# A change to a kernel

A Trainium2 kernel in raw Bass. Each change is traced through the code before it is run; then its result is given, and at the end why.

## The inputs

From the reference program:

~~~python
kernel_name = 'mk_vit_tower_d1_tok_img1024_r4_5d6909'
~~~

The reference program's inputs, by name, type and shape:

~~~text
x: float32 [16, 3, 96, 96]
L0_tok_W: float32 [768, 256]
L0_tok_b: float32 [256]
L0_tok_class_token: float32 [1, 1, 256]
L0_tok_pos_emb: float32 [1, 37, 256]
L0_attn_w_qkv: float32 [256, 768]
L0_attn_w_o: float32 [256, 256]
L0_ffn_w_queries: float32 [256, 256]
L0_ffn_keys: float32 [4, 128, 2, 32]
L0_ffn_down_embed: float32 [4096, 256]
L0_ffn_up_embed: float32 [4096, 256]
L0_ffn_w_gate: float32 [512, 256]
L0_ffn_w_up: float32 [512, 256]
L0_ffn_w_down: float32 [256, 512]
~~~

## The kernel

This version passes the check below. Parts that the changes do not touch are left out, as marked.

~~~python
import concourse.bass as bass
from concourse import mybir
from contextlib import ExitStack
F32 = mybir.dt.float32
F16 = mybir.dt.float16
F32R = mybir.dt.float32r
BF16 = mybir.dt.bfloat16
U32 = mybir.dt.uint32
ALU = mybir.AluOpType
ACT = mybir.ActivationFunctionType
AX = mybir.AxisListType
B, CIN, IMG, PATCH = 16, 3, 96, 16
SIDE = IMG // PATCH
D = 256
S = SIDE * SIDE + 1
T = B * S
KC_TOK = CIN * PATCH * PATCH // 128
DC = D // 128
H, DK = 16, 16
QR = 32
RT = 128 // QR
HR = H // RT
PER = 111 // S
GROUPS = [(b, min(PER, B - b)) for b in range(0, B, PER)]
ROWS = PER * S
FULL = B // PER
LEFT = B - FULL * PER
PAIRS = H // 2
FH, NK, FN, TOPK = 4, 128, 32, 8
SLOTS = FH * TOPK
E = 4096
EX = E // NK
INTER = 512
IC = INTER // 128
Q = 4
TT = 32
TILES = -(-T // 128)
TP = TILES * 128
BANK = 512
HALF = T // 2
ACT_HEADS = (1, 2)
POOL_HEADS = (3,)
SEGS = [4, 4, 4, 4, 16]
ROUND = 8
RING = 4
SPLITS = 4
EPS = 1e-5
WSCALE = float(2 ** 14)
NEG = -1e30
C_ID = 0
C_COS = C_ID + 128
C_SIN = C_COS + S
C_CAUSAL = C_SIN + S
C_HEAD = C_CAUSAL + S
C_PAR = C_HEAD + HR
C_IOTA = C_PAR + 2 * DK
C_QUAD = C_IOTA + 128
C_ALL = C_QUAD + Q
def valid(j):
    return min(TT, (T - j * 128) // Q)
def vit_tower(nc, patches, w_tok, pos_rows, add_rows, w_qkv, w_o, wq_t, keys_bd, down_t, up_e,
              gate_t, up_t, wdown_t, consts, out):
    ctx = ExitStack()
    with ctx:
        def sb(name, shape, dt=F32):
            return ctx.enter_context(nc.sbuf_tensor(name, shape, dt))
        def sem(name):
            return ctx.enter_context(nc.semaphore(name))
        con = sb("con", [128, C_ALL])
        ident = con[:, C_ID:C_ID + 128]
        ident_h = sb("ident_h", [128, 128], BF16)
        causal_h = sb("causal_h", [128, S], BF16)
        slot_a_words = RING * 2 * Q * EX * ROUND // 2
        w_words = DC * D + 2 * FH * NK + 2 * TP
        late = sb("late", [128, max(slot_a_words, w_words)])
        A = late[:, 0:slot_a_words].bitcast(F16).rearrange("p (i c a x t) -> p i c a x t", i=RING, c=ROUND // 2, a=2 * Q, x=EX)
        w_at = [0]
        def late_part(*dims):
            width = dims[0] * dims[1]
            w_at[0] += width
            return late[:, w_at[0] - width:w_at[0]].rearrange("p (a b) -> p a b", a=dims[0])
        wqT = late_part(DC, D)
        keysBD = late_part(2, FH * NK).rearrange("p a (h k) -> p a h k", h=FH)
        qT = late_part(2, TP)
        downT = sb("downT", [128, IC, D])
        ue = sb("ue", [128, EX, D])
        rows = sb("rows", [128, TILES * D])
        hnT = rows[:, 0:DC * T].rearrange("p (k t) -> p k t", k=DC)
        resid = rows[:, :].rearrange("p (j d) -> p j d", j=TILES)
        actT = sb("actT", [128, IC, T])
        de = sb("de", [128, 2, DC, 256])
        de_hi = sb("de_hi", [128, SPLITS, DC, 256], F32R)
        de_lo = sb("de_lo", [128, SPLITS, DC, 256], F32R)
        gate_hi = sb("gate_hi", [128, DC, INTER], F32R)
        gate_lo = sb("gate_lo", [128, DC, INTER], F32R)
        hn_hi = sb("hn_hi", [128, DC, T], F32R)
        hn_lo = sb("hn_lo", [128, DC, T], F32R)
        big = sb("big", [128, EX * T])
        sil = big[:, :].rearrange("p (e t) -> p e t", e=EX)
        at = 0
        def part(width):
            nonlocal at
            at += width
            assert at <= EX * T
            return big[:, at - width:at]
        tok_words = KC_TOK * (T + D)
        early = part(max(tok_words, 2 * B * HR * S))
        patchT = early[:, 0:KC_TOK * T].rearrange("p (k t) -> p k t", k=KC_TOK)
        wtok = early[:, KC_TOK * T:tok_words].rearrange("p (k n) -> p k n", k=KC_TOK)
        kexp = early[:, 0:2 * B * HR * S].rearrange("p (a b h s) -> p a b h s", a=2, b=B, h=HR)
        slot_words = max(14 * D, RING * ROUND * 128 // 2)
        slots_base = nc.sbuf_base
        slots = sb("slots", [128, slot_words])
        slots_h = slots[:, :].bitcast(F16)
        R = slots_h[:, 0:RING * ROUND * 128].rearrange("p (i c y t) -> p i c y t", i=RING, c=ROUND // 2, y=128)
# ... lines 116 to 131 left out
        pT = part(2 * PAIRS * ROWS).rearrange("p (g c r) -> p g c r", g=2, c=PAIRS)
        rot_at = at - 2 * H * S - 2 * PAIRS * ROWS
        rot = big[:, rot_at:rot_at + 4 * T].rearrange("p (i t) -> p i t", i=4)
        oT = part(2 * 2 * ROWS).rearrange("p (g a r) -> p g a r", g=2, a=2)
# ... lines 136 to 140 left out
        red = sb("red", [128, 3, H])
        top = sb("top", [128, 2, FH, TOPK])
        topi = sb("topi", [128, 2, FH, TOPK], U32)
        topf = sb("topf", [128, 2, FH, TOPK])
        cand = sb("cand", [128, FH, TOPK, TOPK])
        best = sb("best", [128, FH, TOPK])
        besti = sb("besti", [128, FH, TOPK], U32)
        sel = sb("sel", [128, 2, FH, TOPK], U32)
        self_ = sb("self_", [128, 2, FH, TOPK])
        pick = sb("pick", [128, 2, FH, TOPK])
        oneh = sb("oneh", [128, FH, TOPK, TOPK])
        iota_rep = sb("iota_rep", [128, 128, 2], F16)
        over = sb("over", [128, FH, TOPK])
        ex = sb("ex", [128, TILES, FH, TOPK])
        den = sb("den", [128, TILES, FH])
        pack = sb("pack", [128, TILES, 4, SLOTS], F16)
        packT = sb("packT", [128, TILES, 4, TT], F16)
        eqx = sb("eqx", [128, ROUND // 2, EX, 2], F16)
        wsel = sb("wsel", [128, TILES, TT // 2, 2, Q, 2], F16)
        fin = xn
        sg = slots[:, 6 * D:6 * D + T]
        kT = slots[:, 0:DC * T].rearrange("p (a t) -> p a t", a=DC)
        ps = ctx.enter_context(nc.psum_tensor("ps", [128, 8, 512], F32))
        def flat(bank, width):
            return ps[:, bank:bank + 2, :].rearrange("p a c -> p (a c)")[:, 0:width]
        def halves(tile):
            return tile.rearrange("p (a t) -> p a t", a=2)
        h_dram = nc.dram_tensor("h_scratch", (T, D), F32, kind="Internal").ap()
        ld_con, ld_pos = sem("ld_con"), sem("ld_pos")
        ld_x = [sem(f"ld_x{k}") for k in range(KC_TOK)]
        ld_wtok = [sem(f"ld_wtok{k}") for k in range(KC_TOK)]
        ld_qkv, ld_wo, ld_nat, ld_ue = sem("ld_qkv"), sem("ld_wo"), sem("ld_nat"), sem("ld_ue")
        ld_de = [sem("ld_de0"), sem("ld_de1")]
        ld_res, st_h = sem("ld_res"), sem("st_h")
        st_out = [sem("st_out0"), sem("st_out1")]
        var_ready, rstd_ready = sem("var_ready"), sem("rstd_ready")
        dve_chain, pool_chain = sem("dve_chain"), sem("pool_chain")
        s_const, s_zero = sem("s_const"), sem("s_zero")
        ld_gate, ld_upw, ld_down = sem("ld_gate"), sem("ld_upw"), sem("ld_down")
        act_gated, gated_lo = sem("act_gated"), sem("gated_lo")
        pe_emb, xn_ready, pe_xn, xnT_ready = sem("pe_emb"), sem("xn_ready"), sem("pe_xn"), sem("xnT_ready")
        kexp_pool, q_ready, pe_qk, rope_done, kT_ready, kexp_dve, kexp_act = (
            sem("kexp_pool"), sem("q_ready"), sem("pe_qk"), sem("rope_done"), sem("kT_ready"), sem("kexp_dve"), sem("kexp_act"))
        pe_vT, vT_ready, pe_v, v_dve, v_act = sem("pe_vT"), sem("vT_ready"), sem("pe_v"), sem("v_dve"), sem("v_act")
# ... lines 185 to 187 left out
        hn_ready, pe_hn, hnT_ready, hn_lo_ready, h_ready = (
            sem("hn_ready"), sem("pe_hn"), sem("hnT_ready"), sem("hn_lo_ready"), sem("h_ready"))
        pe_q, qT_ready, pe_sim, sim_read = sem("pe_q"), sem("qT_ready"), sem("pe_sim"), sem("sim_read")
        pe_gate, pe_gu, gate_act, gu_done = (
            sem("pe_gate"), sem("pe_gu"), sem("gate_act"), sem("gu_done"))
# ... lines 193 to 195 left out
        pe_p, g_ready, pe_out, fin_ready = sem("pe_p"), sem("g_ready"), sem("pe_out"), sem("fin_ready")
        rounds = [(j, t0, min(ROUND, valid(j) - t0)) for j in range(TILES) for t0 in range(0, valid(j), ROUND)]
        NG = len(GROUPS)
        NG_BANKS = 6
        def load_experts(queue, e2, slot):
            queue.dma_start(de[:, slot, :, :],
                            down_t[:, e2 * 256:(e2 + 1) * 256].rearrange("(k p) n -> p k n", p=128)
                            ).then_inc(ld_de[slot], 16)
        block = ctx.enter_context(nc.Block())
        @block.sync
        def _(sp):
            for k in range(KC_TOK):
                sp.dma_start(patchT[:, k, :], patches[k * 128:(k + 1) * 128, :]).then_inc(ld_x[k], 16)
            sp.dma_start(posful[:, :], pos_rows).then_inc(ld_pos, 16)
            sp.dma_start(addend[:, :], add_rows).then_inc(ld_pos, 16)
            sp.dma_start(wqkv[:, :, :], w_qkv.rearrange("(k p) n -> p k n", p=128)).then_inc(ld_qkv, 16)
            sp.dma_start(wo[:, :, :], w_o.rearrange("(k p) n -> p k n", p=128)).then_inc(ld_wo, 16)
            sp.dma_start(wqT, wq_t.rearrange("(k p) n -> p k n", p=128)).then_inc(ld_nat, 16)
            sp.dma_start(keysBD.rearrange("p a h k -> p a (h k)"), keys_bd.rearrange("a p n -> p a n")).then_inc(ld_nat, 16)
            for e2 in range(2):
                load_experts(sp, e2, e2)
            sp.dma_start(downT[:, :, :], wdown_t.rearrange("(c p) n -> p c n", p=128)).then_inc(ld_down, 16)
            sp.wait_ge(pe_v, B // 2)
            sp.dma_start(gate_raw, gate_t.rearrange("(k p) n -> p k n", p=128)).then_inc(ld_gate, 16)
            sp.dma_start(up_raw, up_t.rearrange("(k p) n -> p k n", p=128)).then_inc(ld_upw, 16)
            for gi, (b0, n) in enumerate(GROUPS):
                sp.wait_ge(h_ready, gi + 1)
                sp.dma_start(h_dram[b0 * S:(b0 + n) * S, :], h[0:n * S, gi, :]).then_inc(st_h, 16)
            up_v = up_e.rearrange("(e p) n -> p e n", p=128)
            w = EX // 4
            def load_up(c):
                sp.wait_ge(pe_wo, NG)
                sp.dma_start(ue[:, c * w:(c + 1) * w, :], up_v[:, c * w:(c + 1) * w, :]).then_inc(ld_ue, 16)
            for e2 in range(2, EX // 2):
                sp.wait_ge(split_ready, 2 * (e2 - 1))
                load_experts(sp, e2, e2 % 2)
                if e2 % 4 == 1:
                    load_up(e2 // 4 - 1)
            load_up(3)
            sp.wait_ge(st_h, 16 * NG)
            sp.wait_ge(pe_s, EX)
            for j in range(TILES):
                r = Q * valid(j)
                sp.dma_start(resid[0:r, j, :], h_dram[j * 128:j * 128 + r, :]).then_inc(ld_res, 16)
            for j in range(TILES):
                r = Q * valid(j)
                sp.wait_ge(fin_ready, j + 1)
                sp.dma_start(out[j * 128:j * 128 + r, :], fin[0:r, j % 2, :]).then_inc(st_out[j % 2], 16)
            for i in range(2):
                sp.wait_ge(st_out[i], 16 * len(range(i, TILES, 2)))
        @block.gpsimd
        def _(pool):
            nc.gpsimd.memset(nhalf[:, :], -0.5).then_inc(pool_chain, 1)
            nc.gpsimd.memset(qpad, 0.0).then_inc(s_zero, 1)
            nc.gpsimd.memset(qT[:, :, (TILES - 1) * 128:TP], 0.0).then_inc(s_zero, 1)
            def rstd(i, gi):
                r = GROUPS[gi][1] * S
                pool.wait_ge(var_ready, i + 1)
                nc.gpsimd.tensor_scalar(veps[0:r, :], mv[0:r, 1:2], EPS, None, ALU.add).then_inc(pool_chain, 1)
                pool.wait_ge(pool_chain, i + 2)
                nc.gpsimd.tensor_tensor(rs[0:r, :], veps[0:r, :], nhalf[0:r, :], ALU.pow).then_inc(rstd_ready, 1)
            for gi in range(NG):
                rstd(gi, gi)
            for a in range(2):
                pool.wait_ge(kT_ready, a + 1)
                for hh in POOL_HEADS:
                    head = con[:, C_HEAD + hh:C_HEAD + hh + 1].unsqueeze(2).broadcast_to([128, B, S])
                    nc.gpsimd.tensor_tensor(kexp[:, a, :, hh, :], kT[:, a, :].rearrange("p (b s) -> p b s", s=S),
                                            head, ALU.mult).then_inc(kexp_pool, 1)
            for i in range(EX // 2):
# ... lines 266 to 276 left out
        def _(act):
            for k in range(KC_TOK):
                act.dma_start(wtok[:, k, :], w_tok[k * 128:(k + 1) * 128, :]).then_inc(ld_wtok[k], 16)
            act.dma_start(con[:, :], consts[:, :]).then_inc(ld_con, 16)
            act.wait_ge(ld_con, 16)
# ... lines 282 to 285 left out
            def xn_copy(gi):
                b0, n = GROUPS[gi]
                act.wait_ge(pe_xn, gi + 1)
                r = n * S
                nc.scalar.copy(xnT[:, :, b0 * S:b0 * S + r],
                               ps[:, 6 + gi % 2, 0:2 * r].rearrange("p (k t) -> p k t", k=2)).then_inc(xnT_ready, 1)
            for gi in range(NG):
                xn_copy(gi)
            def gated_copy(u):
                if u == 0:
                    act.wait_ge(ld_gate, 16)
                if u == 2:
                    act.wait_ge(ld_upw, 16)
                src, dst = ((gate_raw, gate_hi), (up_raw, up_hi))[u // 2]
                nc.scalar.copy(dst[:, u % 2, :], src[:, u % 2, :]).then_inc(act_gated, 1)
            def spread(a):
                act.wait_ge(kT_ready, a + 1)
                for hh in ACT_HEADS:
                    nc.scalar.mul(kexp[:, a, :, hh, :], kT[:, a, :].rearrange("p (b s) -> p b s", s=S),
                                  con[:, C_HEAD + hh:C_HEAD + hh + 1]).then_inc(kexp_act, 1)
            for c in range(DC):
                act.wait_ge(pe_vT, c + 1)
# ... lines 308 to 312 left out
            def values(u):
                act.wait_ge(pe_v, u + 1)
                for e in range(2):
                    nc.scalar.mul(
                        vblk[0:2 * S, 2 * u:2 * u + 2, :].rearrange("p b (c e d) -> p (b c) e d", e=2, d=DK)[:, :, e],
                        ps[0:2 * S, 4 + u % 4, :].rearrange("p (c e d) -> p c e d", e=2, d=DK)[:, :, e],
                        con[0:2 * S, C_PAR + e * DK:C_PAR + e * DK + 1]).then_inc(v_act, 1)
            def exponentials(gi):
                r = GROUPS[gi][1] * S
                act.wait_ge(sc_sub, gi + 1)
                nc.scalar.activation(pr[0:r, gi % 2], pr[0:r, gi % 2], ACT.Exp,
                                     scale=DK ** -0.5).then_inc(exp_done, 1)
            def hn_copy(gi):
                b0, n = GROUPS[gi]
                r = n * S
                act.wait_ge(pe_hn, gi + 1)
                for dst in (hnT, hn_hi):
                    nc.scalar.copy(dst[:, :, b0 * S:b0 * S + r],
                                   ps[:, 6, 256:256 + 2 * r].rearrange("p (k t) -> p k t", k=2)).then_inc(hnT_ready, 1)
# ... lines 332 to 360 left out
            for p in range(2):
                act.wait_ge(pe_q, p + 1)
                nc.scalar.copy(qT[:, p, 0:BANK], ps[:, 2 + 2 * p, :]).then_inc(qT_ready, 1)
                nc.scalar.copy(qT[:, p, BANK:TP].rearrange("p (q t) -> p q t", q=Q)[:, :, 0:valid(TILES - 1)],
                               ps[:, 3 + 2 * p, 0:T - BANK].rearrange("p (q t) -> p q t", q=Q)).then_inc(qT_ready, 1)
            e = 0
            act.wait_ge(st_h, 16 * NG)
            for j, seg in enumerate(SEGS):
                for i in range(seg):
                    if j == TILES - 1 and i == 5:
                        act.wait_ge(lg_ready, TILES)
                        nc.scalar.activation(ex[:, :, :, :], ex[:, :, :, :], ACT.Exp).then_inc(lg_exp, 1)
                    act.wait_ge(pe_s, e + 1)
# ... lines 374 to 381 left out
        def _(dve):
            counts, newest = {}, []
            def chain(ins, then=dve_chain):
                counts[then] = counts.get(then, 0) + 1
                ins.then_inc(then, 1)
                newest[:] = [(then, counts[then])]
            def behind():
                dve.wait_ge(*newest[0])
            norms = [0]
            def norm(rows, src, dst, then):
                norms[0] += 1
                behind()
                chain(nc.vector.bn_stats(stats[0:rows, :], src))
                behind()
                chain(nc.vector.bn_aggr(mv[0:rows, :], stats[0:rows, :]), var_ready)
                dve.wait_ge(rstd_ready, norms[0])
                behind()
                chain(nc.vector.tensor_scalar(dst, src, mv[0:rows, 0:1], rs[0:rows, :],
                                              ALU.subtract, ALU.mult), then)
            dve.wait_ge(ld_pos, 16 * 2)
            chain(nc.vector.tensor_tensor(posful[0:ROWS, :], posful[0:ROWS, :], addend[0:ROWS, :], ALU.add))
            for gi, (b0, n) in enumerate(GROUPS):
                r = n * S
                dve.wait_ge(pe_emb, gi + 1)
                behind()
                chain(nc.vector.tensor_tensor(h[0:r, gi, :], ps[0:r, gi, 0:D], posful[0:r, :], ALU.add))
                if gi >= 2:
                    dve.wait_ge(pe_xn, gi - 1)
                norm(r, h[0:r, gi, :], xn[0:r, gi % 2, :], xn_ready)
            cosb = con[:, C_COS:C_COS + S].unsqueeze(1).unsqueeze(1).broadcast_to([128, 2, B // 2, S])
            sinb = con[:, C_SIN:C_SIN + S].unsqueeze(1).unsqueeze(1).broadcast_to([128, 2, B // 2, S])
            def rotate(t):
                dve.wait_ge(pe_qk, t + 1)
                for i, (odd, table) in enumerate(((0, cosb), (1, sinb), (0, sinb), (1, cosb))):
                    src = ps[:, 4 * t + odd:4 * t + 4:2, 0:HALF].rearrange("p a (b s) -> p a b s", s=S)
                    behind()
                    chain(nc.vector.tensor_tensor(rot[:, i, :].rearrange("p (a b s) -> p a b s", a=2, s=S),
                                                  src, table, ALU.mult), rope_done if i == 3 else dve_chain)
                behind()
# ... lines 421 to 424 left out
            rotate(1)
            dve.wait_ge(s_zero, 1)
            for a, (i, op) in enumerate(sides):
                window = qpad[:, a, :].rearrange("p (i x) -> p i x", i=PER)[:, :, 0:FULL * ROWS]
# ... lines 429 to 441 left out
            def values(u):
                dve.wait_ge(pe_v, u + 1)
                chain(nc.vector.tensor_tensor(
                    vblk[0:2 * S, 2 * u:2 * u + 2, :].rearrange("p b (c d) -> p (b c) d", d=2 * DK),
                    ps[0:2 * S, 4 + u % 4, :].rearrange("p (c d) -> p c d", d=2 * DK), par, ALU.mult), v_dve)
            def softmax_front(gi):
                r = GROUPS[gi][1] * S
                dve.wait_ge(pe_sc, gi + 1)
                if gi >= 2:
                    dve.wait_ge(pe_pT, gi - 1)
                sc = ps[0:r, 0:RT, 0:HR * S].rearrange("p a (h s) -> p a h s", s=S)
                behind()
                chain(nc.vector.tensor_reduce(red[0:r, 0, :].rearrange("p (a h) -> p a h", a=RT), sc, AX.X, ALU.max))
                behind()
                chain(nc.vector.tensor_tensor(pr[0:r, gi % 2].rearrange("p (a h) s -> p a h s", a=RT), sc,
                                              red[0:r, 0, :].rearrange("p (a h) -> p a h", a=RT).unsqueeze(3)
                                              .broadcast_to([r, RT, HR, S]), ALU.subtract), sc_sub)
            def softmax_back(gi):
                r = GROUPS[gi][1] * S
                dve.wait_ge(exp_done, gi + 1)
                behind()
                chain(nc.vector.tensor_reduce(red[0:r, 1, :], pr[0:r, gi % 2], AX.X, ALU.add))
                behind()
                chain(nc.vector.reciprocal(red[0:r, 2, :], red[0:r, 1, :]))
                behind()
                chain(nc.vector.tensor_tensor(pr[0:r, gi % 2], pr[0:r, gi % 2],
                                              red[0:r, 2, :].unsqueeze(2).broadcast_to([r, H, S]), ALU.mult),
                      prob_ready)
            def hidden(gi):
                r = GROUPS[gi][1] * S
                dve.wait_ge(pe_wo, gi + 1)
                behind()
                chain(nc.vector.tensor_tensor(h[0:r, gi, :], ps[0:r, 7, 0:D], h[0:r, gi, :], ALU.add), h_ready)
                if gi >= 2:
                    dve.wait_ge(pe_hn, gi - 1)
                norm(r, h[0:r, gi, :], xn[0:r, gi % 2, :], hn_ready)
            def gated_rest(u):
                dve.wait_ge(act_gated, u + 1)
                raw, hi, lo = ((gate_raw, gate_hi, gate_lo), (up_raw, up_hi, up_lo))[u // 2]
                behind()
                chain(nc.vector.tensor_tensor(lo[:, u % 2, :], raw[:, u % 2, :], hi[:, u % 2, :].bitcast(F32),
                                              ALU.subtract), gated_lo)
# ... lines 484 to 495 left out
                    gated_rest(0)
                    gated_rest(1)
                hidden(gi - 1)
            hidden(NG - 1)
            gated_rest(2)
            gated_rest(3)
            for groups in (range(NG - 1), range(NG - 1, NG)):
                dve.wait_ge(hnT_ready, 2 * (groups.stop))
                cols = slice(groups.start * ROWS, min(T, groups.stop * ROWS))
                chain(nc.vector.tensor_tensor(hn_lo[:, :, cols], hnT[:, :, cols], hn_hi[:, :, cols].bitcast(F32),
                                              ALU.subtract), hn_lo_ready)
            iota8 = con[:, C_IOTA:C_IOTA + TOPK]
            def by_pairs(row):
                return row.rearrange("p (c t) -> p c t", t=2)
            def build_slots(i):
                j, t0, w = rounds[i]
                c = w // 2
                if i == 0:
                    dve.wait_ge(pe_sim, 2 * TILES)
                    dve.wait_ge(pe_gu, IC)
                if i >= RING:
                    dve.wait_ge(pe_p, i - RING + 1)
                s_i = i % RING
                behind()
                chain(nc.vector.tensor_tensor(eqx[:, 0:c], iota_rep[:, 0:EX, :].unsqueeze(1).broadcast_to([128, c, EX, 2]),
                                              by_pairs(packT[:, j, 0, t0:t0 + w]).unsqueeze(2)
                                              .broadcast_to([128, c, EX, 2]), ALU.is_equal))
                chain(nc.vector.tensor_tensor(R[:, s_i, 0:c], iota_rep[:, :, :].unsqueeze(1).broadcast_to([128, c, 128, 2]),
                                              by_pairs(packT[:, j, 1, t0:t0 + w]).unsqueeze(2)
                                              .broadcast_to([128, c, 128, 2]), ALU.is_equal))
                behind()
                chain(nc.vector.tensor_tensor(
                    A[:, s_i, 0:c],
                    eqx[:, 0:c].unsqueeze(2).broadcast_to([128, c, 2 * Q, EX, 2]),
                    wsel[:, j, t0 // 2:t0 // 2 + c].rearrange("p c a q t -> p c (a q) t").unsqueeze(3)
                    .broadcast_to([128, c, 2 * Q, EX, 2]), ALU.mult), slots_ready)
            for j in range(TILES):
                for p in range(2):
                    dve.wait_ge(pe_sim, 2 * j + p + 1)
                    simv = ps[:, 6 + p, :].rearrange("p (h k) -> p h k", h=FH)
                    behind()
                    for hh in range(FH):
                        chain(nc.vector.max(top[:, p, hh, :], simv[:, hh, :]))
                    behind()
                    for hh in range(FH):
                        chain(nc.vector.max_index(topi[:, p, hh, :], top[:, p, hh, :], simv[:, hh, :]),
                              sim_read if hh == FH - 1 else dve_chain)
                behind()
                chain(nc.vector.tensor_copy(topf[:, :, :, :], topi[:, :, :, :]))
                chain(nc.vector.tensor_tensor(cand[:, :, :, :],
                                              top[:, 0].unsqueeze(3).broadcast_to([128, FH, TOPK, TOPK]),
                                              top[:, 1].unsqueeze(2).broadcast_to([128, FH, TOPK, TOPK]), ALU.add))
                behind()
                cf = cand[:, :, :, :].rearrange("p h i j -> p h (i j)")
                for hh in range(FH):
                    chain(nc.vector.max(best[:, hh, :], cf[:, hh, :]))
                behind()
                for hh in range(FH):
                    chain(nc.vector.max_index(besti[:, hh, :], best[:, hh, :], cf[:, hh, :]))
                chain(nc.vector.tensor_tensor(ex[:, j], best[:, :, :],
                                              best[:, :, 0:1].broadcast_to([128, FH, TOPK]), ALU.subtract), lg_ready)
                behind()
                chain(nc.vector.tensor_scalar(sel[:, 0], besti[:, :, :], 3, None, ALU.logical_shift_right))
                chain(nc.vector.tensor_scalar(sel[:, 1], besti[:, :, :], TOPK - 1, None, ALU.bitwise_and))
# ... lines 560 to 573 left out
                behind()
                chain(nc.vector.tensor_scalar(over[:, :, :], pick[:, 0], float(EX), float(NK - 1), ALU.is_ge, ALU.mult))
                chain(nc.vector.tensor_scalar(pack[:, j, 0, :].rearrange("p (h k) -> p h k", h=FH), pick[:, 0],
                                              float(EX - 1), None, ALU.min))
                behind()
                chain(nc.vector.tensor_tensor(pack[:, j, 1, :].rearrange("p (h k) -> p h k", h=FH), pick[:, 1],
                                              over[:, :, :], ALU.max))
                if j < IC:
                    dve.wait_ge(gate_act, j + 1)
                    dve.wait_ge(pe_gu, j + 1)
                    chain(nc.vector.scalar_tensor_tensor(halves(actT[:, j, :]), halves(sg), WSCALE,
                                                         ps[:, 4:6, 0:HALF], ALU.mult, ALU.mult), gu_done)
            dve.wait_ge(lg_exp, 1)
            exf = ex[:, :, :, :].rearrange("p j h k -> p (j h) k")
            denf = den[:, :, :].rearrange("p j h -> p (j h)")
# ... lines 589 to 592 left out
            chain(nc.vector.scalar_tensor_tensor(exf, exf, WSCALE,
                                                 denf.unsqueeze(2).broadcast_to([128, TILES * FH, TOPK]),
                                                 ALU.mult, ALU.mult))
            behind()
# ... lines 597 to 603 left out
            behind()
            own = con[:, C_QUAD:C_QUAD + Q].unsqueeze(1).unsqueeze(3).broadcast_to([128, TT // 2, Q, 2])
            for j in range(TILES):
                for a in range(2):
# ... lines 608 to 610 left out
            for i in range(RING):
                build_slots(i)
            dve.wait_ge(sil_ready, EX)
            n_p = 0
            def finish(j):
                v = valid(j)
                dve.wait_ge(pe_out, j + 1)
                if j == 0:
                    dve.wait_ge(ld_res, 16 * TILES)
                if j >= 2:
                    dve.wait_ge(st_out[j % 2], 16 * (j // 2))
                chain(nc.vector.scalar_tensor_tensor(fin[0:Q * v, j % 2, :], ps[0:Q * v, 4 + j % 2, 0:D],
                                                     1.0 / WSCALE, resid[0:Q * v, j, :], ALU.mult, ALU.add),
                      fin_ready)
            for i, (j, t0, w) in enumerate(rounds):
                dve.wait_ge(pe_p, i + 1)
                pv = flat(2 * (i % 2), Q * EX * w).rearrange("p (t q e) -> p q e t", e=EX, q=Q)
                dst = sil[:, :, j * 128:j * 128 + Q * valid(j)].rearrange("p e (q t) -> p q e t", q=Q)
# ... lines 629 to 640 left out
        def _(pe):
            mm, tr = nc.tensor.matmul, nc.tensor.transpose
            def rows_T(gi, ready, bank, done, col=0):
                r = GROUPS[gi][1] * S
                pe.wait_ge(ready, gi + 1)
                for k in range(DC):
                    last = tr(ps[:, bank, col + k * r:col + (k + 1) * r], xn[0:r, gi % 2, k * 128:(k + 1) * 128],
                              ident[0:r, 0:r])
                last.then_inc(done, 1)
            for k in range(KC_TOK):
                pe.wait_ge(ld_x[k], 16)
                pe.wait_ge(ld_wtok[k], 16)
                for gi, (b0, n) in enumerate(GROUPS):
# ... lines 654 to 656 left out
                    if k == KC_TOK - 1:
                        last.then_inc(pe_emb, 1)
            pe.wait_ge(ld_con, 16)
            for gi in range(NG - 1):
# ... lines 661 to 663 left out
            def rope_input(t, a, odd):
                base = (D, 0)[t]
                for k in range(DC):
                    last = mm(ps[:, 4 * t + 2 * a + odd, 0:HALF], wqkv[:, k, base + odd:base + D:2],
                              xnT[:, k, a * HALF:(a + 1) * HALF], start=(k == 0), stop=(k == DC - 1))
                return last
# ... lines 670 to 682 left out
            for c in range(DC):
                for a in range(2):
                    for k in range(DC):
                        last = mm(ps[:, 2 * c + a, 0:HALF], wqkv[:, k, 2 * D + c * 128:2 * D + (c + 1) * 128],
                                  xnT[:, k, a * HALF:(a + 1) * HALF], start=(k == 0), stop=(k == DC - 1))
                last.then_inc(pe_vT, 1)
            def values(u):
                for i in range(2):
                    b = 2 * u + i
                    for c in range(DC):
                        last = tr(ps[0:2 * S, 4 + u % 4, i * D + c * 128:i * D + (c + 1) * 128],
                                  vT[:, c, b, :, :].rearrange("p two s -> p (two s)"), ident)
                last.then_inc(pe_v, 1)
            def scores(gi):
                b0, n = GROUPS[gi]
# ... lines 698 to 703 left out
                for b in range(n):
                    w0 = (b * FULL + gi) * ROWS
                    for a in range(2):
                        for i in range(RT):
                            own = slice(QR * i, QR * (i + 1))
                            last = mm(ps[0:r, i, 0:HR * S],
                                      qpad[own, a, w0:w0 + r] if gi < FULL else q_left[own, a, :],
                                      kexp[own, a, b0 + b].rearrange("p h s -> p (h s)"),
                                      start=False, stop=(a == 1 and b == n - 1))
                last.then_inc(pe_sc, 1)
            def probs_T(gi):
                r = GROUPS[gi][1] * S
                pe.wait_ge(prob_ready, gi + 1)
                if gi >= 1:
                    pe.wait_ge(pT_ready, gi)
                for c in range(PAIRS):
                    last = tr(ps[0:2 * S, 4 + c // 4, (c % 4) * r:(c % 4 + 1) * r],
                              pr[0:r, gi % 2, 2 * c:2 * c + 2, :].rearrange("p h s -> p (h s)"), ident[0:r, 0:r])
                last.then_inc(pe_pT, 1)
            def attend(gi):
                b0, n = GROUPS[gi]
# ... lines 725 to 729 left out
                for i in range(n):
                    for c in range(PAIRS):
                        p0 = 32 * (c % 4)
                        col = 128 * (c // 4) + i * S
                        last = mm(ps[p0:p0 + 32, 6, col:col + S],
                                  vblk[0:2 * S, b0 + i, 32 * c:32 * c + 32],
                                  pT[0:2 * S, gi % 2, c, i * S:(i + 1) * S], start=True, stop=True,
                                  tile_position=(0, p0))
                last.then_inc(pe_o, 1)
            def project(gi):
                r = GROUPS[gi][1] * S
                pe.wait_ge(oT_ready, gi + 1)
                if gi >= 1:
                    pe.wait_ge(h_ready, gi)
                for k in range(DC):
                    last = mm(ps[0:r, 7, 0:D], oT[:, gi % 2, k, 0:r], wo[:, k, :], start=(k == 0),
                              stop=(k == DC - 1))
                last.then_inc(pe_wo, 1)
            pe.wait_ge(vT_ready, 4)
            pe.wait_ge(rope_done, 2)
# ... lines 750 to 771 left out
                if gi + 2 < NG:
                    scores(gi + 2)
                attend(gi)
                project(gi)
                if gi >= 1:
                    rows_T(gi - 1, hn_ready, 6, pe_hn, 256)
            pe.wait_ge(hnT_ready, 2 * (NG - 1))
            rows_T(NG - 1, hn_ready, 6, pe_hn, 256)
            pe.wait_ge(hnT_ready, 2 * NG)
            pe.wait_ge(ld_nat, 16 * 2)
            for p in range(2):
                for a in range(2):
                    for k in range(DC):
                        cols = (slice(0, BANK), slice(BANK, T))[a]
                        last = mm(ps[:, 2 + 2 * p + a, 0:cols.stop - cols.start], wqT[:, k, p * 128:(p + 1) * 128],
                                  hnT[:, k, cols],
                                  start=(k == 0), stop=(k == DC - 1))
                last.then_inc(pe_q, 1)
            def sims(j, p):
                if j >= 1:
                    pe.wait_ge(sim_read, 2 * (j - 1) + p + 1)
                mm(ps[:, 6 + p, :], qT[:, p, j * 128:(j + 1) * 128],
                   keysBD[:, p, :, :].rearrange("p h k -> p (h k)"), start=True, stop=True).then_inc(pe_sim, 1)
            pe.wait_ge(qT_ready, 2)
            def gated(bank, w, c, done):
                hi, lo = w
                for a in range(2):
                    parts = [(wt, src, k) for k in range(DC) for wt, src in ((hi, hn_hi), (hi, hn_lo), (lo, hn_hi))]
                    for n, (wt, src, k) in enumerate(parts):
                        last = mm(ps[:, bank + a, 0:HALF], wt[:, k, c * 128:(c + 1) * 128],
                                  src[:, k, a * HALF:(a + 1) * HALF], start=(n == 0), stop=(n == len(parts) - 1))
                last.then_inc(done, 1)
            pe.wait_ge(hn_lo_ready, 2)
            e = 0
            for j, seg in enumerate(SEGS):
                for i in range(seg):
                    if j >= 1 and i < 2:
                        pe.wait_ge((gate_act, gu_done)[i], j)
                    if e % 2 == 0:
                        pe.wait_ge(split_ready, 2 * (e // 2 + 1))
                    if e >= 2:
                        pe.wait_ge(sil_ready, e - 1)
                    if e == 1:
                        pe.wait_ge(qT_ready, 4)
                    for a in range(2):
                        parts = [(half, src, k) for k in range(DC)
                                 for half, src in ((de_hi, hn_hi), (de_hi, hn_lo), (de_lo, hn_hi))]
                        own = slice(128 * (e % 2), 128 * (e % 2) + 128)
                        for n, (half, src, k) in enumerate(parts):
                            last = mm(ps[:, 2 + 2 * (e % 2) + a, 0:HALF], half[:, (e // 2) % SPLITS, k, own],
                                      src[:, k, a * HALF:(a + 1) * HALF], start=(n == 0), stop=(n == len(parts) - 1))
                    last.then_inc(pe_s, 1)
                    if e == 1:
                        sims(0, 0)
                        sims(0, 1)
                    e += 1
                if j < IC:
                    pe.wait_ge(sil_ready, e - 1)
                    if j == 0:
                        pe.wait_ge(gated_lo, 2 * DC)
                    gated(2, (gate_hi, gate_lo), j, pe_gate)
                    pe.wait_ge(sil_ready, e)
                    gated(4, (up_hi, up_lo), j, pe_gu)
                if j + 1 < TILES:
                    sims(j + 1, 0)
                    sims(j + 1, 1)
            n_p = 0
            def experts(j, lo, hi, n_g):
                v = valid(j)
                acc = ps[0:Q * v, 4 + j % 2, 0:D]
                if lo == 0:
                    if j == 0:
                        pe.wait_ge(sil_ready, EX)
                        pe.wait_ge(ld_ue, 16 * 4)
                        pe.wait_ge(ld_down, 16)
                    if j >= 2:
                        pe.wait_ge(fin_ready, j - 1)
                    for c in range(IC):
                        mm(acc, actT[:, c, j * 128:j * 128 + Q * v], downT[:, c, :], start=(c == 0), stop=False)
                    pe.wait_ge(g_ready, n_g)
                for e in range(lo, hi):
                    last = mm(acc, sil[:, e, j * 128:j * 128 + Q * v], ue[:, e, :], start=False, stop=(e == EX - 1))
                if hi == EX:
                    last.then_inc(pe_out, 1)
            for j in range(TILES):
                n_g, done = n_p, 0
                n_r = -(-valid(j) // ROUND)
                for i in range(n_r):
# ... lines 860 to 869 left out
                    for t in range(w):
                        dense = flat(2 * (n_p % 2), 2 * BANK)[:, Q * EX * t:Q * EX * (t + 1)]
                        for a in range(2):
                            last = mm(dense, R[:, n_p % RING, t // 2, :, t % 2],
                                      A[:, n_p % RING, t // 2, Q * a:Q * (a + 1), :, t % 2]
                                      .rearrange("p q x -> p (q x)"),
                                      start=(a == 0), stop=(a == 1))
                    last.then_inc(pe_p, 1)
                    n_p += 1
            experts(TILES - 1, 0, EX, n_p)
def constants():
    import numpy as np
    c = np.zeros((128, C_ALL), np.float32)
    c[:, C_ID:C_ID + 128] = np.eye(128)
    half = DK // 2
    freq = (1.0 / np.float32(10000.0) ** (np.arange(half, dtype=np.float32) / half)).astype(np.float32)
    ang = (np.arange(S, dtype=np.float32)[None, :] * freq[:, None]).astype(np.float32)
    pair = np.arange(128) % half
    c[:, C_COS:C_COS + S] = np.cos(ang)[pair]
    c[:, C_SIN:C_SIN + S] = np.sin(ang)[pair]
    row = np.arange(128) % S
    c[:, C_CAUSAL:C_CAUSAL + S] = np.where(np.arange(S)[None, :] <= row[:, None], 0.0, NEG)
    c[:, C_HEAD:C_HEAD + HR] = np.arange(HR)[None, :] == (np.arange(128) % QR // half)[:, None]
    c[:, C_PAR:C_PAR + 2 * DK] = (np.arange(2 * DK) // DK)[None, :] == (np.arange(128) // S)[:, None]
    c[:, C_IOTA:C_IOTA + 128] = np.arange(128)[None, :]
    c[:, C_QUAD:C_QUAD + Q] = np.arange(Q)[None, :] == (np.arange(128) // SLOTS)[:, None]
    return c
def layouts(x, w_tok, b_tok, cls_tok, pos, w_qkv, w_o, w_queries, keys, down_e, up_e, w_gate, w_up, w_down):
    import numpy as np
    cells = x.reshape(B, CIN, SIDE, PATCH, SIDE, PATCH).transpose(1, 3, 5, 0, 2, 4).reshape(CIN * PATCH * PATCH, B, S - 1)
    patches = np.zeros((CIN * PATCH * PATCH, B, S), x.dtype)
    patches[:, :, 1:] = cells
    pos_rows = np.zeros((128, D), x.dtype)
    add_rows = np.zeros((128, D), x.dtype)
    pos_rows[0:ROWS] = np.tile(pos[0], (PER, 1))
    add_rows[0:ROWS] = b_tok[None, :]
    add_rows[0:ROWS:S] = cls_tok[0]
    keys_bd = np.zeros((2, FH, FN, FH, NK), x.dtype)
    for hh in range(FH):
        keys_bd[:, hh, :, hh, :] = keys[hh].transpose(1, 2, 0)
    return {"patches": patches.reshape(CIN * PATCH * PATCH, T), "w_tok": w_tok, "pos_rows": pos_rows,
            "add_rows": add_rows, "w_qkv": w_qkv, "w_o": w_o, "wq_t": w_queries.T,
            "keys_bd": keys_bd.reshape(2, FH * FN, FH * NK), "down_t": down_e.T, "up_e": up_e,
            "gate_t": w_gate.T, "up_t": w_up.T, "wdown_t": w_down.T}
_INS = ["x", "L0_tok_W", "L0_tok_b", "L0_tok_class_token", "L0_tok_pos_emb", "L0_attn_w_qkv", "L0_attn_w_o",
        "L0_ffn_w_queries", "L0_ffn_keys", "L0_ffn_down_embed", "L0_ffn_up_embed", "L0_ffn_w_gate",
        "L0_ffn_w_up", "L0_ffn_w_down"]
def kernel(**inputs):
    import numpy as _np
    import concourse.bacc as _bacc
    from concourse.bass_utils import run_bass_kernel_spmd as _run
    nc = _bacc.Bacc("TRN2", target_bir_lowering=False, num_devices=1)
    arrays, args = {}, []
    for name, a in layouts(*(_np.asarray(inputs[n]) for n in _INS)).items():
        a = _np.ascontiguousarray(a)
        arrays[f"in_{name}"] = a
        args.append(nc.dram_tensor(f"in_{name}", a.shape, mybir.dt.from_np(a.dtype), kind="ExternalInput").ap())
    c = constants()
    arrays["in_consts"] = c
    args.append(nc.dram_tensor("in_consts", c.shape, F32, kind="ExternalInput").ap())
    out = nc.dram_tensor("out_0", (T, D), F32, kind="ExternalOutput").ap()
    vit_tower(nc, *args, out)
    r = _run(nc, [arrays], core_ids=[0])
    return r.results[0]["out_0"].reshape(B, S, D)
~~~

## The check

Each version is built for the chip and then run in the instruction-level simulator with its race detector on. The run must end, and the outputs must be finite and agree with the reference within bounds. A version can fail by a data race, a semaphore race, a deadlock, NaN or inf, wrong values, a read of memory that it has not written, or a refusal by the build. The simulator fills memory that was never written with NaN and refuses most reads of bytes that still belong to an earlier tile.

## Change 1, to the kernel above

~~~diff
--- before.py
+++ after.py
@@ -43,6 +43,7 @@
 SEGS = [4, 4, 4, 4, 16]
 ROUND = 8
 RING = 4
+SIM_BANKS = (0, 1, 6, 7)
 SPLITS = 4
 EPS = 1e-5
 WSCALE = float(2 ** 14)
@@ -58,7 +59,7 @@
 C_ALL = C_QUAD + Q
 def valid(j):
     return min(TT, (T - j * 128) // Q)
-def vit_tower(nc, patches, w_tok, pos_rows, add_rows, w_qkv, w_o, wq_t, keys_bd, down_t, up_e,
+def vit_tower(nc, patches, w_tok, pos_rows, add_rows, w_qkv, w_o, wq_t, keys_t, down_t, up_e,
               gate_t, up_t, wdown_t, consts, out):
     ctx = ExitStack()
     with ctx:
@@ -71,7 +72,7 @@
         ident_h = sb("ident_h", [128, 128], BF16)
         causal_h = sb("causal_h", [128, S], BF16)
         slot_a_words = RING * 2 * Q * EX * ROUND // 2
-        w_words = DC * D + 2 * FH * NK + 2 * TP
+        w_words = DC * D + 2 * NK + 2 * TP
         late = sb("late", [128, max(slot_a_words, w_words)])
         A = late[:, 0:slot_a_words].bitcast(F16).rearrange("p (i c a x t) -> p i c a x t", i=RING, c=ROUND // 2, a=2 * Q, x=EX)
         w_at = [0]
@@ -80,7 +81,7 @@
             w_at[0] += width
             return late[:, w_at[0] - width:w_at[0]].rearrange("p (a b) -> p a b", a=dims[0])
         wqT = late_part(DC, D)
-        keysBD = late_part(2, FH * NK).rearrange("p a (h k) -> p a h k", h=FH)
+        keysT = late_part(2, NK)
         qT = late_part(2, TP)
         downT = sb("downT", [128, IC, D])
         ue = sb("ue", [128, EX, D])
@@ -163,6 +164,8 @@
         ps = ctx.enter_context(nc.psum_tensor("ps", [128, 8, 512], F32))
         def flat(bank, width):
             return ps[:, bank:bank + 2, :].rearrange("p a c -> p (a c)")[:, 0:width]
+        def similar(p, hh):
+            return ps[:, SIM_BANKS[hh], p * NK:(p + 1) * NK]
         def halves(tile):
             return tile.rearrange("p (a t) -> p a t", a=2)
         h_dram = nc.dram_tensor("h_scratch", (T, D), F32, kind="Internal").ap()
@@ -211,7 +214,7 @@
             sp.dma_start(wqkv[:, :, :], w_qkv.rearrange("(k p) n -> p k n", p=128)).then_inc(ld_qkv, 16)
             sp.dma_start(wo[:, :, :], w_o.rearrange("(k p) n -> p k n", p=128)).then_inc(ld_wo, 16)
             sp.dma_start(wqT, wq_t.rearrange("(k p) n -> p k n", p=128)).then_inc(ld_nat, 16)
-            sp.dma_start(keysBD.rearrange("p a h k -> p a (h k)"), keys_bd.rearrange("a p n -> p a n")).then_inc(ld_nat, 16)
+            sp.dma_start(keysT, keys_t.rearrange("a p n -> p a n")).then_inc(ld_nat, 16)
             for e2 in range(2):
                 load_experts(sp, e2, e2)
             sp.dma_start(downT[:, :, :], wdown_t.rearrange("(c p) n -> p c n", p=128)).then_inc(ld_down, 16)
@@ -511,7 +514,7 @@
                 j, t0, w = rounds[i]
                 c = w // 2
                 if i == 0:
-                    dve.wait_ge(pe_sim, 2 * TILES)
+                    dve.wait_ge(pe_sim, TILES)
                     dve.wait_ge(pe_gu, IC)
                 if i >= RING:
                     dve.wait_ge(pe_p, i - RING + 1)
@@ -531,14 +534,13 @@
                     .broadcast_to([128, c, 2 * Q, EX, 2]), ALU.mult), slots_ready)
             for j in range(TILES):
                 for p in range(2):
-                    dve.wait_ge(pe_sim, 2 * j + p + 1)
-                    simv = ps[:, 6 + p, :].rearrange("p (h k) -> p h k", h=FH)
+                    dve.wait_ge(pe_sim, j + 1)
                     behind()
                     for hh in range(FH):
-                        chain(nc.vector.max(top[:, p, hh, :], simv[:, hh, :]))
+                        chain(nc.vector.max(top[:, p, hh, :], similar(p, hh)))
                     behind()
                     for hh in range(FH):
-                        chain(nc.vector.max_index(topi[:, p, hh, :], top[:, p, hh, :], simv[:, hh, :]),
+                        chain(nc.vector.max_index(topi[:, p, hh, :], top[:, p, hh, :], similar(p, hh)),
                               sim_read if hh == FH - 1 else dve_chain)
                 behind()
                 chain(nc.vector.tensor_copy(topf[:, :, :, :], topi[:, :, :, :]))
@@ -787,11 +789,15 @@
                                   hnT[:, k, cols],
                                   start=(k == 0), stop=(k == DC - 1))
                 last.then_inc(pe_q, 1)
-            def sims(j, p):
+            def sims(j):
                 if j >= 1:
-                    pe.wait_ge(sim_read, 2 * (j - 1) + p + 1)
-                mm(ps[:, 6 + p, :], qT[:, p, j * 128:(j + 1) * 128],
-                   keysBD[:, p, :, :].rearrange("p h k -> p (h k)"), start=True, stop=True).then_inc(pe_sim, 1)
+                    pe.wait_ge(sim_read, 2 * j)
+                for p in range(2):
+                    for hh in range(FH):
+                        own = slice(FN * hh, FN * (hh + 1))
+                        last = mm(similar(p, hh), qT[own, p, j * 128:(j + 1) * 128], keysT[own, p, :],
+                                  start=True, stop=True)
+                last.then_inc(pe_sim, 1)
             pe.wait_ge(qT_ready, 2)
             def gated(bank, w, c, done):
                 hi, lo = w
@@ -822,8 +828,7 @@
                                       src[:, k, a * HALF:(a + 1) * HALF], start=(n == 0), stop=(n == len(parts) - 1))
                     last.then_inc(pe_s, 1)
                     if e == 1:
-                        sims(0, 0)
-                        sims(0, 1)
+                        sims(0)
                     e += 1
                 if j < IC:
                     pe.wait_ge(sil_ready, e - 1)
@@ -833,8 +838,7 @@
                     pe.wait_ge(sil_ready, e)
                     gated(4, (up_hi, up_lo), j, pe_gu)
                 if j + 1 < TILES:
-                    sims(j + 1, 0)
-                    sims(j + 1, 1)
+                    sims(j + 1)
             n_p = 0
             def experts(j, lo, hi, n_g):
                 v = valid(j)
@@ -904,12 +908,10 @@
     pos_rows[0:ROWS] = np.tile(pos[0], (PER, 1))
     add_rows[0:ROWS] = b_tok[None, :]
     add_rows[0:ROWS:S] = cls_tok[0]
-    keys_bd = np.zeros((2, FH, FN, FH, NK), x.dtype)
-    for hh in range(FH):
-        keys_bd[:, hh, :, hh, :] = keys[hh].transpose(1, 2, 0)
+    keys_t = keys.transpose(2, 0, 3, 1).reshape(2, FH * FN, NK)
     return {"patches": patches.reshape(CIN * PATCH * PATCH, T), "w_tok": w_tok, "pos_rows": pos_rows,
             "add_rows": add_rows, "w_qkv": w_qkv, "w_o": w_o, "wq_t": w_queries.T,
-            "keys_bd": keys_bd.reshape(2, FH * FN, FH * NK), "down_t": down_e.T, "up_e": up_e,
+            "keys_t": keys_t, "down_t": down_e.T, "up_e": up_e,
             "gate_t": w_gate.T, "up_t": w_up.T, "wdown_t": w_down.T}
 _INS = ["x", "L0_tok_W", "L0_tok_b", "L0_tok_class_token", "L0_tok_pos_emb", "L0_attn_w_qkv", "L0_attn_w_o",
         "L0_ffn_w_queries", "L0_ffn_keys", "L0_ffn_down_embed", "L0_ffn_up_embed", "L0_ffn_w_gate",
~~~

### Trace

1. Hunks in order.
- `SIM_BANKS = (0, 1, 6, 7)`: new constant, one PSUM bank per head.
- Argument `keys_bd` renamed `keys_t`.
- `w_words` shrinks; it sizes `late`.
- `keysT = late_part(2, NK)` replaces `keysBD`; `qT` moves down inside `late`.
- `similar(p, hh)`: PSUM view, bank `SIM_BANKS[hh]`, columns `p*128:(p+1)*128`.
- Key load into `keysT`, on `ld_nat`.
- `build_slots(0)` waits `pe_sim >= TILES`.
- VectorE top-k loop waits `pe_sim >= j + 1` and reads `similar(p, hh)`; `sim_read`.
- `sims(j)`: eight K=32 matmuls, `pe_sim` once, wait `sim_read >= 2*j`.
- Two call sites of `sims`.
- Host layout `keys_t`, and its dictionary entry.

2. Constants and space. S = 37, T = 592, TILES = 5, TP = 640, EX = 32, HALF = 296. `slot_a_words` = 4·2·4·32·8/2 = 4096. `w_words` goes from 2816 to 512+256+1280 = 2048. The `max` stays 4096, so SBUF use is unchanged. Words of `late`: `wqT` 0..511, `keysT` 512..767, `qT` 768..2047, disjoint. The memset `qT[:, :, (TILES - 1) * 128:TP]` and the ScalarE copies go through the name `qT` and follow it.

3. Host layout. The old code assigned `keys[hh].transpose(1, 2, 0)` to a slice of shape (2, FN, NK), so `keys` is (FH, NK, 2, FN). `keys.transpose(2, 0, 3, 1)` gives (2, FH, FN, NK), reshaped to (2, 128, 128) with row `hh*32 + n`. The DMA view `"a p n -> p a n"` is [128, 2, 128], the shape of `keysT`, 512-byte runs. `ld_nat` still gets two increments of 16, and `pe.wait_ge(ld_nat, 16 * 2)` precedes every `sims`. The argument keeps its position in the dictionary.

4. Values. Old column block hh held the sum over 128 rows of `qT` times a block-diagonal matrix, nonzero only on rows 32hh..32hh+31. New: `lhsT` = `qT[own, p, j*128:(j+1)*128]` is [32, 128], `rhs` = `keysT[own, p, :]` is [32, 128], output [128, 128]. The same products are summed, without the zero terms. The result is equal up to rounding order.

5. Are the matmul operands legal? Both operands start at partition 0, 32, 64, 96 for hh = 0..3, the output at partition 0, 128 fp32 columns inside one bank. The Trainium skill, "TensorE: Matmul & The Clock Gate", states that the tile row must match the operands' start partition at 0/32/64/96, and gives slicing at `32i:32i+32` as the form for small K. Both operands share `own`, which meets that. `scores` prints the same `own` slicing for i up to 3 with no `tile_position`, which shows the builder takes start 96 in that form.

6. Do row tiles collide in a bank? The Trainium skill, "PSUM — Partial Sum Buffer", states that different row tiles may not write one bank at once. Row tile hh writes only `SIM_BANKS[hh]`: 0, 1, 6, 7, all distinct. The p = 0 and p = 1 writes to one bank come from the same row tile. The neighbouring full-array matmuls write banks 2..5: `ps[:, 2 + 2 * (e % 2) + a]`, `gated(2, ...)`, `gated(4, ...)`. No bank is shared between tiles.

7. Written-bits. The p = 1 matmul has `start=True` in the bank that holds the p = 0 result. That page states the flag clears bits over the bank and leaves data. Each matmul is a whole group, `start=True, stop=True`, so nothing accumulates onto a cleared partial sum, and columns 0..127 stay readable. Later users of banks 0, 1: `dense` begins with `start=(a == 0)`, independent of earlier bits.

8. `pe_sim` counts. One increment per `sims(j)`, on the last matmul; matmuls complete in program order per the TensorE page, so one increment covers eight. Calls: `sims(0)` at e = 1, then `sims(1)`..`sims(4)` after segments j = 0..3: five increments. VectorE waits 1, 1, 2, 2, … 5, 5. `build_slots(0)` waits 5 = TILES, which guards `A` overwriting `qT` and `keysT` in `late`; reachable and sufficient. No other `pe_sim` wait is printed.

9. `sim_read` counts. Two increments per j. `sims(1)` waits 2, `sims(2)` 4, `sims(4)` 8: both p of tile j−1. Does the increment on the hh = 3 `max_index` cover the earlier reads? The four `max` are covered by `behind()` before the `max_index` group; the hh = 0..2 `max_index` precede the incrementing one on VectorE's strict FIFO queue, the structure the old code used for one bank. The value cannot pass 2j before `sims(j)` finishes, as the next increment sits behind `pe_sim >= j + 1`, so the wait is met by one fixed increment. During VectorE's reads TensorE writes none of 0, 1, 6, 7.

10. Deadlock? TensorE at `sims(1)` has already incremented `pe_sim` to 1; VectorE reaches both `sim_read` increments of j = 0 with only `pe_sim >= 1` and its own chain. Old `sims(1, 1)` needed the same value 2. For j ≥ 1, VectorE first needs `gate_act` and `pe_gu` of tile j−1, which come from `gated` calls issued before `sims(j)`. No cycle appears.

11. Banks 0 and 1 before `sims(0)`: the new PSUM use. Printed users: embedding (`ps[0:r, gi, 0:D]`), rope, `vT`, then `scores` writing `ps[0:r, i]`, i = 0..3, read by `softmax_front`. The last read is the subtract with `sc_sub` for group 5. Chain: `sc_sub` → `exponentials` → `exp_done` → `softmax_back` → `prob_ready` → `pe.wait_ge(prob_ready, gi + 1)` in `probs_T`. Further, VectorE's `hn_lo` subtract comes after all attention work and TensorE runs `pe.wait_ge(hn_lo_ready, 2)` before the expert loop. Both order the old reads before `sims(0)`. Parts of `scores` and `attend` are left out. Banks 6 and 7 keep their old guards, `hnT_ready >= 2 * NG` and the `hidden` chain.

12. Banks 0 and 1 during and after the expert loop. The printed writes there use 2..5; ScalarE's expert reads are in left-out lines and follow `pe_s` and `pe_gate`, whose banks are 2..5. Next writer: `dense = flat(2 * (n_p % 2), 2 * BANK)`, banks 0–1 at n_p = 0. Is it ordered after VectorE's last read, `similar(1, 1)` at j = 4? It reads `R` and `A`, produced by `build_slots`, which follows the whole j loop on VectorE with `behind()` between and increments `slots_ready`. TensorE's waits there are lines 860 to 869, left out; its operands require `slots_ready`, which carries that order.

13. `qT` readiness. `sims(0)` reads both p, after `pe.wait_ge(qT_ready, 4)` at e = 1, covering all four copies. The padding columns of tile 4 come from the unchanged memset, so all 128 rows written to PSUM are defined and each `similar` read covers written columns.

14. Weighing. No fault follows from the printed lines. The riskiest new access is the write of `sims(0)` into banks 0 and 1, closed by `pe.wait_ge(hn_lo_ready, 2)`; next is the `dense` write there, resting on `slots_ready` in left-out lines. The version is expected to pass.

Verdict before the run: it passes the check (chance of passing: 85 in 100).

### Result

The version passed the check. It also gave the right result on a Trainium2 chip.

## Why change 1 passed

A near version failed with a data race:

~~~text
PsumBankConflict: PSUM bank conflict (core 0): DVE READ(ps) and the earlier PE WRITE(ps) both use PSUM bank 0, partitions 0-31, and nothing orders them: the earlier instruction is PE instruction #493 and engine DVE is only synchronized with PE instructions through #492.
Prior Instruction I-1834 :  PE Matmult out=[dt.float32@ps_set+128:[[4096, 128], [1, 128]]] in=[dt.float32@late_set+640:[[4096, 32], [1, 128]], dt.float32@late_set+1408:[[4096, 32], [1, 128]]] start_tensor_calc=True stop_tensor_calc=True tile_size=(32, 128) tile_position=(0, 0) 
[cut]
~~~

From that version to this one (the hunks that bear on the fault; 2 others are left out):

~~~diff
--- before.py
+++ after.py
@@ -165,7 +165,6 @@
         def flat(bank, width):
             return ps[:, bank:bank + 2, :].rearrange("p a c -> p (a c)")[:, 0:width]
-        def similar(j, p, hh):
-            at = NK * (2 * (j % 2) + p)
-            return ps[:, SIM_BANKS[hh], at:at + NK]
+        def similar(p, hh):
+            return ps[:, SIM_BANKS[hh], p * NK:(p + 1) * NK]
         def halves(tile):
             return tile.rearrange("p (a t) -> p a t", a=2)
@@ -536,11 +535,11 @@
             for j in range(TILES):
                 for p in range(2):
-                    dve.wait_ge(pe_sim, 2 * j + p + 1)
+                    dve.wait_ge(pe_sim, j + 1)
                     behind()
                     for hh in range(FH):
-                        chain(nc.vector.max(top[:, p, hh, :], similar(j, p, hh)))
+                        chain(nc.vector.max(top[:, p, hh, :], similar(p, hh)))
                     behind()
                     for hh in range(FH):
-                        chain(nc.vector.max_index(topi[:, p, hh, :], top[:, p, hh, :], similar(j, p, hh)),
+                        chain(nc.vector.max_index(topi[:, p, hh, :], top[:, p, hh, :], similar(p, hh)),
                               sim_read if hh == FH - 1 else dve_chain)
                 behind()
@@ -791,11 +790,12 @@
                                   start=(k == 0), stop=(k == DC - 1))
                 last.then_inc(pe_q, 1)
-            def sims(j, p):
-                if j >= 2:
-                    pe.wait_ge(sim_read, 2 * (j - 2) + p + 1)
-                for hh in range(FH):
-                    own = slice(FN * hh, FN * (hh + 1))
-                    last = mm(similar(j, p, hh), qT[own, p, j * 128:(j + 1) * 128], keysT[own, p, :],
-                              start=True, stop=True)
+            def sims(j):
+                if j >= 1:
+                    pe.wait_ge(sim_read, 2 * j)
+                for p in range(2):
+                    for hh in range(FH):
+                        own = slice(FN * hh, FN * (hh + 1))
+                        last = mm(similar(p, hh), qT[own, p, j * 128:(j + 1) * 128], keysT[own, p, :],
+                                  start=True, stop=True)
                 last.then_inc(pe_sim, 1)
             pe.wait_ge(qT_ready, 2)
@@ -829,6 +829,5 @@
                     last.then_inc(pe_s, 1)
                     if e == 1:
-                        sims(0, 0)
-                        sims(0, 1)
+                        sims(0)
                     e += 1
                 if j < IC:
~~~

With one bank per head, the p = 0 and p = 1 results share each of banks 0, 1, 6, 7. The deciding rule comes from the Trainium skill, "PSUM — Partial Sum Buffer", and the message agrees: two engines on one bank × quadrant collide even at disjoint columns.

This version keeps them apart both ways. `last.then_inc(pe_sim, 1)` follows all eight matmuls of `sims(j)`, and `dve.wait_ge(pe_sim, j + 1)` holds every read until then. `pe.wait_ge(sim_read, 2 * j)` holds the next writes until both p of tile j−1 are read.

The near version incremented once per p and kept `dve.wait_ge(pe_sim, 2 * j + p + 1)`. At j = 0, p = 0 that is 1, met by `sims(0, 0)`, which ends at PE #492. I-1834, #493, opens `sims(0, 1)`: output `ps_set+128`, inputs `late_set+640` (512 + 128, `keysT` at p = 1) and `late_set+1408` (768 + 640, `qT` at p = 1). It writes columns 128..255 of bank 0 while VectorE reads that bank, likely the first `max` on columns 0..127.

The original kernel had the same wait; `ps[:, 6 + p, :]` gave each p its own bank. The near version's `if j >= 2` also left tile 1's writes with no printed wait on tile 0's reads; the message shown does not report this.

The trace in hindsight. Steps 8 and 9 decided it: one `pe_sim` increment covers all eight matmuls, and `sim_read >= 2j` keeps TensorE out of banks 0, 1, 6, 7 during the reads. Step 14 ranked the handover of banks 0 and 1 from attention as riskiest; the near version broke instead on p = 0 and p = 1 sharing a bank, which step 9 closed in its last sentence. The message's offsets 640 and 1408 confirm step 2's layout. Step 5 inferred the builder's tile position from `scores`; steps 11 and 12 rested partly on left-out lines, among them the `slots_ready` wait. The passing run settles these for the build and the race detector.

To carry over. When a change packs results that had separate PSUM banks into columns of one bank, recheck each producer and consumer wait by bank × quadrant: the reader must wait for every matmul into that bank × quadrant, and the next matmul for every read of it.
